# Transformer block: WKV gating, chunked memory attention, output projection, SiLU feed-forward

A Trainium2 kernel in Tile, and a series of changes to it. Each change is traced through the code, then its result is given.

The kernel first computes decays and gates, and runs the first bidirectional scans of `wkv` on the vector engine; the rest are traced inside the loop below and park their results in DRAM tiles. For two pairs of batches it then loops over head groups: `load_group` splits weights into float32r high and low parts, `values` and `project` form products in PSUM, and `attend` generators advance between those products, building a running `mem` per head. While `PE.fixed` is true, each product carries an edge to the product before it, so the tensor engine keeps the traced order. `project_out` multiplies finished heads by `wo`, adds the residual and gates `park2`. After `attn.close()` new pools hold the feed-forward phase, which accumulates into `x1`; slots and semaphores follow from the tracked reads and writes.

## The inputs

The reference program's inputs, by name, type and shape:

~~~text
x: float32 [4, 512, 512]
fside_BxSxS_0: float32 [4, 512, 512]
cond_512: float32 [4, 128]
L0_cond_w: float32 [512]
L0_cond_u: float32 [512]
L0_attn_Wq: float32 [512, 2048]
L0_attn_Wk: float32 [512, 2048]
L0_attn_Wv: float32 [512, 2048]
L0_attn_Wo: float32 [2048, 512]
L0_attn_betas: float32 [1, 16, 1, 128]
L0_cond2_w: float32 [512]
L0_cond2_u: float32 [512]
L0_ffn_W1: float32 [2048, 512]
L0_ffn_W2: float32 [512, 2048]
L0_ffn_W3: float32 [2048, 512]
~~~

## The kernel

This version passes the check below.

~~~python
import math
from contextlib import ExitStack, nullcontext
import concourse.bass as bass
import concourse.tile as tile
from concourse import mybir
from concourse._compat import with_exitstack
F32 = mybir.dt.float32
FR = mybir.dt.float32r
AF = mybir.ActivationFunctionType
ALU = mybir.AluOpType
AX = mybir.AxisListType
PSUM = bass.MemoryType.PSUM
DRAM = bass.MemoryType.DRAM
P = 128
NB, T, C = 4, 512, 512
NC = C // P
H = 16
NG = H // 2
NS = T // P
HID = 2048
DQ = 32
NH = HID // P
EXP30 = math.exp(30.0)
BIG = 3e38
EXP_LN_SET = 6
NJ = 16
NI = P // NJ
HB = 8
LATER = 150
STEP = 2
@with_exitstack
def tile_block(
    ctx: ExitStack,
    tc: tile.TileContext,
    xT: bass.AP,
    xB: bass.AP,
    fT: bass.AP,
    condT: bass.AP,
    cw: bass.AP,
    betas: bass.AP,
    wqk: bass.AP,
    wv: bass.AP,
    wo: bass.AP,
    w13: bass.AP,
    w2: bass.AP,
    had: bass.AP,
    eyes: bass.AP,
    mask: bass.AP,
    outT: bass.AP,
):
    nc = tc.nc
    V, S, G = nc.vector, nc.scalar, nc.gpsimd
    class Queue:
        fixed, last = False, None
        def put(self, r):
            if self.fixed and self.last is not None:
                tc.add_manual_dep(
                    r.ins,
                    self.last.name,
                    mybir.DependencyInfo(mybir.DependencyClass.NoSync, mybir.DependencyReason.DATA),
                    reason="order of the products",
                )
            self.last = r.ins
            return r
        def matmul(self, *a, **k):
            return self.put(nc.tensor.matmul(*a, **k))
        def transpose(self, *a, **k):
            return self.put(nc.tensor.transpose(*a, **k))
    PE = Queue()
    scale = 1.0 / math.sqrt(P)
    def dma(out, in_):
        nc.sync.dma_start(out=out, in_=in_)
    class later:
        def __init__(self, n):
            self.n = n
        def __enter__(self):
            self.p = tc.cur_priority
            tc.cur_priority = self.p + self.n
        def __exit__(self, *a):
            tc.cur_priority = self.p
    S.add_instruction(
        mybir.InstLoadActFuncSet(
            name=nc.get_next_instruction_name(), engine=S.engine, ins=[], outs=[], act_func_set_id=EXP_LN_SET
        )
    )
    const = ctx.enter_context(tc.tile_pool(name="const", bufs=1))
    dram = ctx.enter_context(tc.tile_pool(name="park", bufs=1, space=DRAM))
    park2 = dram.tile([NB, P, NC, 2, NS, P // 2], F32, name="park2")
    parka = dram.tile([NB, P, NC, T], F32, name="parka")
    parkx = dram.tile([NB, P, NC, T], F32, name="parkx")
    parky = dram.tile([NB, P, NC, T], F32, name="parky")
    parkw = dram.tile([NH, P, C // DQ, DQ], F32, name="parkw")
    parkh = dram.tile([C // DQ, P, NH, DQ], F32, name="parkh")
    parkb = dram.tile([2, H * P], F32, name="parkb")
    condt = const.tile([P, NB], F32, name="condt")
    dma(condt, condT)
    cws = const.tile([P, 4, NC], F32, name="cws")
    dma(cws, cw)
    eye = const.tile([P, 2, P], F32, name="eye")
    dma(eye, eyes)
    ident, perm = eye[:, 0, :], eye[:, 1, :]
    masks = const.tile([P, P], F32, name="masks")
    dma(masks, mask)
    hads = const.tile([P, P], F32, name="hads")
    dma(hads, had)
    ones = const.tile([P, P], F32, name="ones")
    V.memset(ones, 1.0)
    mz0 = const.tile([P, P + 1], F32, name="mz0")
    V.memset(mz0[:, 0:P], 0.0)
    V.memset(mz0[:, P : P + 1], -1.0 / P)
    def sigmoid(out, in_):
        S.activation(out, in_, AF.Exp, scale=-1.0)
        V.tensor_scalar(out, out, 1.0, None, ALU.add)
        V.reciprocal(out, out)
    tf = const.tile([P, NB], F32, name="tf")
    cb = const.tile([P, NB], F32, name="cb")
    hb = const.tile([P, NB], F32, name="hb")
    dec = const.tile([P, 2, NB, NC], F32, name="dec")
    rest = const.tile([P, 2, NB, NC], F32, name="rest")
    with tc.tile_pool(name="ini", bufs=1) as ini, tc.tile_pool(
        name="inip", bufs=1, space=PSUM
    ) as inip:
        ps = inip.tile([P, NB], F32, name="ps_tf")
        PE.matmul(ps, ones, condt, start=True, stop=True)
        sigmoid(tf, ps)
        row = ini.tile([16, P], F32, name="row")
        dma(row, betas)
        sg = ini.tile([16, P], F32, name="sg")
        sigmoid(sg, row)
        ng = ini.tile([16, P], F32, name="ng")
        om = ini.tile([16, P], F32, name="om")
        V.tensor_scalar(ng, sg, -1.0, None, ALU.mult)
        V.tensor_scalar(om, sg, -1.0, 1.0, ALU.mult, ALU.add)
        dma(parkb[0].rearrange("(h v) -> h v", v=P), ng)
        dma(parkb[1].rearrange("(h v) -> h v", v=P), om)
        V.tensor_scalar(cb, tf, -0.2, -0.8, ALU.mult, ALU.add)
        V.tensor_scalar(hb, tf, 0.5, 0.5, ALU.mult, ALU.add)
        ew = ini.tile([P, 2, NC], F32, name="ew")
        S.activation(ew, cws[:, 0:2, :], AF.Exp)
        S.activation(ew, ew, AF.Exp, scale=-1.0)
        for i in range(2):
            for b in range(NB):
                V.tensor_scalar(dec[:, i, b, :], ew[:, i, :], hb[:, b : b + 1], None, ALU.mult)
        lo = ini.tile([P, 2, NB, NC], F32, name="lo")
        V.tensor_scalar(lo, dec, -1.0, 1.0, ALU.mult, ALU.add)
        V.scalar_tensor_tensor(rest, dec, 1.0, lo, ALU.add, ALU.mult)
    def split(hi, lo, src, eng_hi, eng_lo):
        if eng_hi is S:
            S.copy(hi, src)
        else:
            eng_hi.tensor_copy(hi, src)
        eng_lo.tensor_tensor(lo, src, hi.bitcast(F32), ALU.subtract)
    attn = ExitStack()
    apool = attn.enter_context(tc.tile_pool(name="acts", bufs=1))
    cpool = attn.enter_context(tc.tile_pool(name="cond", bufs=1))
    def wkv(pool, b, c, which, done):
        dcol = dec[:, which, b, c : c + 1]
        d_bc = dcol.to_broadcast([P, T])
        kt = pool.tile([P, T], F32, name="kt")
        dma(kt, fT[b, :, c, :])
        e = pool.tile([P, T], F32, name="e")
        S.activation(e, kt, AF.Exp)
        eu = pool.tile([P, T], F32, name="eu")
        mark = S.activation(eu, kt, AF.Exp, bias=cws[:, 2 + which, c : c + 1])
        V.tensor_scalar(e, e, EXP30, None, ALU.min)
        ev = pool.tile([P, T], F32, name="ev")
        G.tensor_tensor(ev, e, kt, ALU.mult)
        last = pool.tile([P, 2], F32, name="last")
        for n, x in enumerate((e, ev)):
            V.tensor_tensor_scan(x, d_bc, x, 0.0, ALU.mult, ALU.add)
            V.tensor_tensor(last[:, n : n + 1], x[:, T - 1 : T], dcol, ALU.mult)
            S.mul(x, x, rest[:, which, b, c : c + 1])
            V.tensor_tensor_scan(x[:, ::-1], d_bc, x[:, ::-1], last[:, n : n + 1], ALU.mult, ALU.add)
        V.tensor_scalar(eu, eu, EXP30, None, ALU.min)
        G.tensor_tensor(e, e, eu, ALU.add)
        G.tensor_tensor(eu, eu, kt, ALU.mult)
        G.tensor_tensor(ev, ev, eu, ALU.add)
        done(ev, e, eu, kt)
        return mark.ins
    def ratio(num, den, y, b):
        S.activation(y, den, AF.Ln)
        S.activation(y, y, AF.Exp, scale=-1.0)
        G.tensor_tensor(den, den, y, ALU.mult)
        V.scalar_tensor_tensor(y, den, 2.0, y, ALU.subtract, ALU.mult)
        V.scalar_tensor_tensor(num, num, cb[:, b : b + 1], y, ALU.mult, ALU.mult)
    def cond1(pool, b, c, done):
        def fin(num, den, y, kt):
            xt = kt if pool is cpool else pool.tile([P, T], F32, name="xt")
            dma(xt, xT[b, :, c, :])
            S.activation(xt, xt, AF.Exp, scale=-1.0)
            G.tensor_scalar(xt, xt, 1.0, 1.0, ALU.add, ALU.mult)
            V.scalar_tensor_tensor(den, den, 1e-8, xt, ALU.max, ALU.mult)
            V.tensor_scalar(den, den, BIG, None, ALU.min)
            ratio(num, den, y, b)
            done(num)
        return wkv(pool, b, c, 0, fin)
    def cond2_pre(pool, b, c):
        def fin(num, den, y, kt):
            V.tensor_scalar(den, den, 1e-8, BIG, ALU.max, ALU.min)
            ratio(num, den, y, b)
            nv = num.rearrange("p (s half r) -> p s half r", s=NS, half=2)
            for half in range(2):
                dma(park2[b - b % 2 + half, :, c, b % 2], nv[:, :, half, :])
        return wkv(pool, b, c, 1, fin)
    def w2_products(pool, ps_pool, q):
        raw = pool.tile([P, NH, DQ], F32, name="w2raw")
        dma(raw, w2[q])
        ps = ps_pool.tile([P, NH, DQ], F32, name="big")
        nc.tensor.matmul(ps, hads, raw, start=True, stop=True)
        a = pool.tile([P, NH, DQ], F32, name="w2out")
        S.mul(a, ps, 1.0 / math.sqrt(HID))
        dma(parkh[q], a)
    def w2_sums(q):
        a = cpool.tile([P, NH, DQ], F32, name="kt")
        dma(a, parkh[q])
        o = cpool.tile([P, NH, DQ], F32, name="ev")
        for st in range(4):
            s = 1 << st
            av = a.rearrange("p (n two s) d -> p n two (s d)", two=2, s=s)
            ov = o.rearrange("p (n two s) d -> p n two (s d)", two=2, s=s)
            G.tensor_tensor(ov[:, :, 0], av[:, :, 0], av[:, :, 1], ALU.add)
            G.tensor_tensor(ov[:, :, 1], av[:, :, 0], av[:, :, 1], ALU.subtract)
            a, o = o, a
        dma(parkw[:, :, q, :].rearrange("j p d -> p j d"), a)
    wp = attn.enter_context(tc.tile_pool(name="w", bufs=1))
    jp = attn.enter_context(tc.tile_pool(name="job", bufs=2))
    pbig = attn.enter_context(tc.tile_pool(name="pbig", bufs=3, space=PSUM))
    psml = attn.enter_context(tc.tile_pool(name="psml", bufs=1, space=PSUM))
    def load_split(src, name, bufs):
        hi = wp.tile([P, 1024], FR, name=name + "hi", bufs=bufs)
        lo = wp.tile([P, 1024], FR, name=name + "lo", bufs=bufs)
        for i in range(2):
            raw = wp.tile([P, 512], F32, name="raw", bufs=2)
            dma(raw, src[:, bass.ts(i, 512)])
            split(hi[:, bass.ts(i, 512)], lo[:, bass.ts(i, 512)], raw, V, G)
        return hi, lo
    def load_group(g):
        ws = {}
        def qk(i):
            w = load_split(wqk[2 * g + i].rearrange("p a c k -> p (a c k)"), "qk", 3)
            ws[f"qk{i}"] = [t.rearrange("p (a c k) -> p a c k", a=2, c=NC) for t in w]
        qk(0)
        w = load_split(wv[g].rearrange("p c k -> p (c k)"), "v", 1)
        ws["v"] = [t.rearrange("p (c k) -> p c k", c=NC) for t in w]
        qk(1)
        for i, n in enumerate(("nbe", "omb")):
            t = wp.tile([P, 2 * P], F32, name=n, bufs=2)
            dma(t, parkb[i : i + 1, 256 * g : 256 * g + 256].to_broadcast([P, 256]))
            ws[n] = t.rearrange("p (h v) -> p h v", h=2)
        return ws
    def three(ps, pairs, first=True, last=True):
        n = 3 * len(pairs)
        i = 0
        for (lh, ll), (rh, rl) in pairs:
            for l, r in ((lh, rh), (lh, rl), (ll, rh)):
                PE.matmul(ps, l, r, start=first and i == 0, stop=last and i == n - 1)
                i += 1
    def values(ws, ahi, alo, out):
        vt = jp.tile([P, NS, 2, P + 1], F32, name="vt")
        vs = jp.tile([P, NS, 2, P], F32, name="vs")
        out += [vt, vs]
        G.memset(vt[:, :, :, P : P + 1], -1.0)
        whi, wlo = ws["v"]
        for tp in range(NS // 2):
            ps = pbig.tile([P, 2, 2, P], F32, name="big")
            for i in range(2):
                tsl = bass.ts(2 * tp + i, P)
                for c in range(NC):
                    three(
                        ps[:, i].rearrange("p h v -> p (h v)"),
                        [((ahi[:, c, tsl], alo[:, c, tsl]), (whi[:, c, :], wlo[:, c, :]))],
                        first=c == 0,
                        last=c == NC - 1,
                    )
                    if (i, c) in ((0, 2), (1, 1)):
                        yield
            S.copy(vt[:, 2 * tp : 2 * tp + 2, :, 0:P], ps)
            G.tensor_tensor(
                vs[:, 2 * tp : 2 * tp + 2],
                vt[:, 2 * tp : 2 * tp + 2, :, 0:P],
                ws["omb"][:, None, :, :].to_broadcast([P, 2, 2, P]),
                ALU.mult,
            )
            yield
    def project(ws, i, which, ahi, alo, out):
        whi, wlo = ws[f"qk{i}"]
        ps = pbig.tile([P, T], F32, name="big")
        for c in range(NC):
            for n, (l, r) in enumerate(((whi, ahi), (whi, alo), (wlo, ahi))):
                k = 3 * c + n
                PE.matmul(ps, l[:, which, c, :], r[:, c, :], start=k == 0, stop=k == 3 * NC - 1)
                if k in (3, 7):
                    yield
        full = jp.tile([P, T], F32, name="qk"[which] + "T")
        S.copy(full, ps)
        part = slice(P, T) if which == 0 else slice(0, T - P)
        sg = jp.tile([P, T - P], F32, name="qk"[which] + "s", bufs=3)
        S.activation(sg, full[:, part], AF.Exp)
        V.tensor_scalar(sg, sg, 1.0, None, ALU.min)
        V.scalar_tensor_tensor(sg, full[:, part], 1.0, sg, ALU.add, ALU.max)
        out += [full, sg.rearrange("p (s t) -> p s t", t=P)]
        yield
    def attend(ws, i, vt, vs, kT, ks, qT, qs, ohi, olo):
        yield
        sc = psml.tile([P, NS, P], F32, name="sc")
        for s in range(NS):
            PE.matmul(sc[:, s, :], qT[:, bass.ts(s, P)], kT[:, bass.ts(s, P)], start=True, stop=True)
        pr = jp.tile([P, NS, P], F32, name="pr")
        V.tensor_tensor(pr, sc, masks[:, None, :].to_broadcast([P, NS, P]), ALU.add)
        mx = jp.tile([P, NS], F32, name="mx")
        V.reduce_max(mx, pr, axis=AX.X)
        V.tensor_scalar(mx, mx, -scale, None, ALU.mult)
        sm = jp.tile([P, NS], F32, name="sm")
        for s in range(NS):
            S.activation(
                pr[:, s, :], pr[:, s, :], AF.Exp, bias=mx[:, s : s + 1], scale=scale, accum_out=sm[:, s : s + 1]
            )
        V.reciprocal(sm, sm)
        V.tensor_tensor(pr, pr, sm[:, :, None].to_broadcast([P, NS, P]), ALU.mult)
        kn_ps = psml.tile([P, NS - 1, P], F32, name="tr")
        for s in range(NS - 1):
            PE.transpose(kn_ps[:, s, :], ks[:, s, :], ident)
        kn = jp.tile([P, NS - 1, P], F32, name="kn")
        S.copy(kn, kn_ps)
        yield
        mem = mz0
        ams = []
        for s in range(NS):
            if s > 0:
                n = 2 if s < NS - 1 else 1
                qk_ps = psml.tile([P, 2, P + 1], F32, name="qk")
                if n == 2:
                    PE.matmul(qk_ps[:, 1, :], ks[:, s, :], mem, start=True, stop=True)
                PE.matmul(qk_ps[:, 0, :], qs[:, s - 1, :], mem, start=True, stop=True)
                rd = jp.tile([P, 2], F32, name="rd")
                V.reciprocal(rd[:, 0:n], qk_ps[:, 0:n, P])
                if n == 2:
                    V.scalar_tensor_tensor(
                        vt[:, s, i, 0:P], qk_ps[:, 1, 0:P], rd[:, 1:2], vt[:, s, i, 0:P], ALU.mult, ALU.add
                    )
                am = jp.tile([P, P], F32, name="am", bufs=6)
                V.scalar_tensor_tensor(am, qk_ps[:, 0, 0:P], rd[:, 0:1], ws["nbe"][:, i, :], ALU.mult, ALU.mult)
                ams.append(am)
                yield
            if s < NS - 1:
                up = psml.tile([P, P + 1], F32, name="up")
                PE.matmul(up, kn[:, s, :], vt[:, s, i, :], start=True, stop=True)
                new = jp.tile([P, P + 1], F32, name="mem", bufs=4)
                V.tensor_tensor(new, up, mem, ALU.add)
                mem = new
                yield
            if s == 1:
                pt_ps = psml.tile([P, NS, P], F32, name="tr")
                for t in range(NS):
                    PE.matmul(pt_ps[:, t, :], pr[:, t, :], perm, is_transpose=True, start=True, stop=True)
                pt = jp.tile([P, NS, P], F32, name="pt", bufs=1)
                S.copy(pt, pt_ps)
        yield "out"
        at = psml.tile([P, NS, P], F32, name="at")
        for s in range(NS):
            PE.matmul(at[:, s, :], vs[:, s, i, :], pt[:, s, :], start=True, stop=s == 0)
            if s > 0:
                PE.matmul(at[:, s, :], ams[s - 1], perm, is_transpose=True, start=False, stop=True)
        av = at.rearrange("p s (j i) -> p j s i", j=NJ)
        S.copy(ohi, av)
        V.tensor_tensor(olo, av, ohi.bitcast(F32), ALU.subtract)
    def project_out(k, ohi, olo):
        for c in range(NC):
            ps = pbig.tile([P, T], F32, name="big")
            for jq in range(4):
                raw = op.tile([P, 4, P], F32, name="wor", bufs=2)
                dma(raw, wo[c, jq])
                whi = op.tile([P, 4, P], FR, name="wohi", bufs=2)
                wlo = op.tile([P, 4, P], FR, name="wolo", bufs=2)
                split(whi, wlo, raw, V, G)
                for i in range(4):
                    three(
                        ps,
                        [((whi[:, i, :], wlo[:, i, :]), (ohi[:, 4 * jq + i], olo[:, 4 * jq + i]))],
                        first=jq == i == 0,
                        last=jq == i == 3,
                    )
                    yield
            xc = op.tile([P, T], F32, name="wor", bufs=2)
            dma(xc, xB[k, :, c, :])
            V.tensor_tensor(xc, xc, ps, ALU.add)
            dma(parkx[k, :, c, :], xc)
            S.activation(xc, xc, AF.Exp, scale=-1.0)
            S.activation(xc, xc, AF.Ln, bias=1.0)
            S.activation(xc, xc, AF.Exp, scale=-1.0)
            b2 = wp.tile([P, T], F32, name="raw", bufs=2)
            dma(b2, park2[k, :, c].rearrange("p b s r -> p (b s r)"))
            V.tensor_tensor(b2, b2, xc, ALU.mult)
            dma(parky[k, :, c, :], b2)
    def act_tiles():
        return (
            apool.tile([P, NC, T], FR, name="hi", bufs=2),
            apool.tile([P, NC, T], FR, name="lo", bufs=2),
        )
    acts = {}
    ws = load_group(0)
    with tc.tile_pool(name="start1", bufs=1) as s1, tc.tile_pool(name="start0", bufs=2) as s0, tc.tile_pool(
        name="startw", bufs=4
    ) as sw:
        for b in range(2):
            hi, lo = acts[b] = act_tiles()
            for c in range(NC):
                pool = (cpool, s1)[c % 2] if b else s0
                with tc.issue_after(mark) if b else nullcontext():
                    m = cond1(pool, b, c, lambda a: split(hi[:, c, :], lo[:, c, :], a, S, G))
                mark = mark if b else m
        with later(LATER):
            for q in range(C // DQ):
                w2_products(sw, pbig, q)
    op = attn.enter_context(tc.tile_pool(name="wo", bufs=1, reuse_waits="tile"))
    opool = attn.enter_context(tc.tile_pool(name="heads", bufs=1, reuse_waits="tile"))
    conds = [lambda b=b, c=c: cond2_pre(cpool, b, c) for b in range(2) for c in range(NC)]
    conds += [
        lambda b=b, c=c: cond1(cpool, b, c, lambda a: dma(parka[b, :, c, :], a)) for b in range(2, NB) for c in range(NC)
    ]
    conds += [lambda b=b, c=c: cond2_pre(cpool, b, c) for b in range(2, NB) for c in range(NC)]
    pend = []
    for q in range(C // DQ):
        pend += conds[:1] + [lambda q=q: w2_sums(q)] + conds[1:2]
        conds = conds[2:]
    chains = []
    def advance(stop=None):
        for ch in list(chains):
            ch["wait"] -= 1
            if ch["wait"] > 0 or (ch["part"] == stop and ch["at"] == "out"):
                continue
            try:
                ch["at"] = next(ch["gen"])
                ch["wait"] = STEP
            except StopIteration:
                chains.remove(ch)
    def run(gen, stop=None):
        for _ in gen:
            advance(stop)
    def flat(t):
        return t.rearrange("p j b s h i -> p j (b s h i)")
    waiting = None
    PE.fixed = True
    for pair in range(2):
        for half in range(2):
            k = 2 * pair + half
            ohi = opool.tile([P, NJ, 2, NS, HB, NI], FR, name="ohi")
            olo = opool.tile([P, NJ, 2, NS, HB, NI], FR, name="olo")
            for gg in range(HB // 2):
                g = half * HB // 2 + gg
                for n in range(2):
                    ahi, alo = acts[2 * pair + n]
                    if n == 1 and (pair, g) != (1, NG - 1):
                        nxt = load_group((g + 1) % NG)
                    v = []
                    run(values(ws, ahi, alo, v))
                    for i in range(2):
                        qk = []
                        run(project(ws, i, 1, ahi, alo, qk))
                        run(project(ws, i, 0, ahi, alo, qk))
                        o = (slice(None), slice(None), n, slice(None), 2 * gg + i, slice(None))
                        chains.append(dict(gen=attend(ws, i, *v, *qk, ohi[o], olo[o]), wait=STEP, at=None, part=k))
                        if pend:
                            with later(LATER):
                                pend.pop(0)()
                    if waiting:
                        while any(ch["part"] < k for ch in chains):
                            advance(k)
                        run(project_out(*waiting), k)
                        waiting = None
                    if pair == 0 and g == NG - 1:
                        hi, lo = acts[2 + n] = act_tiles()
                        for c in range(NC):
                            a = wp.tile([P, T], F32, name="raw", bufs=2)
                            dma(a, parka[2 + n, :, c, :])
                            split(hi[:, c, :], lo[:, c, :], a, V, G)
                ws = nxt
            waiting = (k, flat(ohi), flat(olo))
    while chains:
        advance()
    for _ in project_out(*waiting):
        pass
    PE.fixed = False
    attn.close()
    fp = ctx.enter_context(tc.tile_pool(name="ffn", bufs=2, reuse_waits="tile"))
    wf = ctx.enter_context(tc.tile_pool(name="wf", bufs=1, reuse_waits="tile"))
    xf = ctx.enter_context(tc.tile_pool(name="xf", bufs=1, reuse_waits="tile"))
    po = ctx.enter_context(tc.tile_pool(name="po", bufs=4, space=PSUM, reuse_waits="tile"))
    pg = ctx.enter_context(tc.tile_pool(name="pg", bufs=2, space=PSUM, reuse_waits="tile"))
    pl = ctx.enter_context(tc.tile_pool(name="pl", bufs=2, space=PSUM, reuse_waits="tile"))
    x1, acts = {}, {}
    for b in range(NB):
        hi = xf.tile([P, NC, T], FR, name=f"h{b}")
        lo = xf.tile([P, NC, T], FR, name=f"l{b}")
        x1[b] = xf.tile([P, NC, T], F32, name=f"y{b}")
        for c in range(NC):
            b2 = fp.tile([P, T], F32, name="b2")
            dma(b2, parky[b, :, c, :])
            split(hi[:, c, :], lo[:, c, :], b2, V, G)
        dma(x1[b], parkx[b])
        acts[b] = (hi, lo)
    GH = 2
    for g in range(NH // GH):
        w13s, w2s = [], []
        for k in range(GH):
            hc = g * GH + k
            raw = wf.tile([P, 2, NC, P], F32, name="raw13", bufs=2)
            dma(raw, w13[hc])
            hi = wf.tile([P, 2, NC, P], FR, name="w13hi", bufs=4)
            lo = wf.tile([P, 2, NC, P], FR, name="w13lo", bufs=4)
            split(hi, lo, raw, V, G)
            w13s.append((hi, lo))
            raw = wf.tile([P, NC, P], F32, name="raw2", bufs=2)
            dma(raw.rearrange("p q d -> p (q d)"), parkw[hc].rearrange("p q d -> p (q d)"))
            hi = wf.tile([P, NC, P], FR, name="w2hi", bufs=4)
            lo = wf.tile([P, NC, P], FR, name="w2lo", bufs=4)
            split(hi, lo, raw, V, G)
            w2s.append((hi, lo))
        for b in range(NB):
            ahi, alo = acts[b]
            hid = []
            for k in range(GH):
                whi, wlo = w13s[k]
                gp = pg.tile([P, T], F32, name="gp")
                three(gp, [((whi[:, 0, c, :], wlo[:, 0, c, :]), (ahi[:, c, :], alo[:, c, :])) for c in range(NC)])
                lp = pl.tile([P, T], F32, name="lp")
                three(lp, [((whi[:, 1, c, :], wlo[:, 1, c, :]), (ahi[:, c, :], alo[:, c, :])) for c in range(NC)])
                gs = fp.tile([P, T], F32, name="gs")
                S.activation(gs, gp, AF.Silu)
                V.tensor_tensor(gs, gs, lp, ALU.mult)
                hi = fp.tile([P, T], FR, name="hhi", bufs=4)
                lo = fp.tile([P, T], FR, name="hlo", bufs=4)
                split(hi, lo, gs, S, G)
                hid.append((hi, lo))
            for c in range(NC):
                op = po.tile([P, T], F32, name="op")
                three(op, [((w2s[k][0][:, c, :], w2s[k][1][:, c, :]), hid[k]) for k in range(GH)])
                V.tensor_tensor(x1[b][:, c, :], x1[b][:, c, :], op, ALU.add)
                if g == NH // GH - 1:
                    dma(outT[b, :, c, :], x1[b][:, c, :])
def kernel(**inputs):
    import numpy as np
    import concourse.bacc as bacc
    from concourse.bass_utils import run_bass_kernel_spmd
    a = {k: np.asarray(v) for k, v in inputs.items()}
    def chan(x):
        return x.transpose(0, 2, 1).reshape(NB, NC, P, T).transpose(0, 2, 1, 3)
    def blocked(x):
        x = x.reshape(2, 2, P, NC, NS, 2, P // 2)
        return x.transpose(0, 5, 2, 3, 1, 4, 6).reshape(NB, P, NC, T)
    def unblocked(y):
        y = y.reshape(2, 2, P, NC, 2, NS, P // 2)
        return y.transpose(0, 4, 2, 3, 5, 1, 6).reshape(NB, P, NC, T)
    def per_head(w):
        return w.reshape(NC, P, H, P).transpose(2, 1, 0, 3)
    def rows(w):
        return w.reshape(NH, P, NC, P).transpose(0, 3, 2, 1)
    hh = np.array([[1.0]], np.float32)
    for _ in range(7):
        hh = np.block([[hh, hh], [hh, -hh]])
    eye = np.eye(P, dtype=np.float32)
    tri = np.where(np.tril(np.ones((P, P), bool)), 0.0, -1e30).astype(np.float32)
    cols = [a[n].reshape(NC, P).T for n in ("L0_cond_w", "L0_cond2_w", "L0_cond_u", "L0_cond2_u")]
    arrays = {
        "xT": chan(a["x"]),
        "xB": blocked(chan(a["x"])),
        "fT": chan(a["fside_BxSxS_0"]),
        "condT": a["cond_512"].T,
        "cw": np.stack(cols, axis=1),
        "betas": a["L0_attn_betas"].reshape(H, P),
        "wqk": np.stack([per_head(a["L0_attn_Wq"]), per_head(a["L0_attn_Wk"])], axis=2),
        "wv": a["L0_attn_Wv"].reshape(NC, P, NG, 2 * P).transpose(2, 1, 0, 3),
        "wo": a["L0_attn_Wo"].reshape(4, 4, P, NC, P).transpose(3, 0, 2, 1, 4),
        "w13": np.stack([rows(a["L0_ffn_W1"]), rows(a["L0_ffn_W3"])], axis=2),
        "w2": a["L0_ffn_W2"].reshape(C // DQ, DQ, NH, P).transpose(0, 3, 2, 1),
        "had": hh,
        "eyes": np.stack([eye, eye[:, np.arange(P).reshape(NI, NJ).T.reshape(-1)]], axis=1),
        "mask": tri,
    }
    arrays = {k: np.ascontiguousarray(v) for k, v in arrays.items()}
    nc = bacc.Bacc("TRN2", target_bir_lowering=False, num_devices=1)
    args = {
        k: nc.dram_tensor(k, v.shape, mybir.dt.from_np(v.dtype), kind="ExternalInput").ap() for k, v in arrays.items()
    }
    args["outT"] = nc.dram_tensor("outT", (NB, P, NC, T), F32, kind="ExternalOutput").ap()
    with tile.TileContext(nc, schedule_with_timeline_sim=True) as tc:
        tile_block(tc, **args)
    r = run_bass_kernel_spmd(nc, [arrays], core_ids=[0])
    got = unblocked(np.asarray(r.results[0]["outT"]))
    return np.ascontiguousarray(got.transpose(0, 3, 2, 1).reshape(NB, T, C))
~~~

## The check

Each version is built for the chip and then run in the instruction-level simulator with its race detector on. The run must end, and the outputs must be finite and agree with the reference within bounds. A version can fail by a data race (a PSUM bank conflict among them), a semaphore race, a deadlock, NaN or inf, wrong values, a read of memory that it has not written, or a refusal by the build. The simulator fills memory that was never written with NaN and refuses most reads of bytes that still belong to an earlier tile. Tile gives a tile its slot at its first write; tiles of one tag take their slots in the order in which the code first writes them, while other ready work may be reordered; a deadlock over slots is found when the kernel is built.

## Change 1, to the kernel above

~~~diff
--- before.py
+++ after.py
@@ -27,6 +27,7 @@
 NI = P // NJ
 HB = 8
 LATER = 150
+GH = 2
 STEP = 2
 @with_exitstack
 def tile_block(
@@ -101,10 +102,6 @@
     ident, perm = eye[:, 0, :], eye[:, 1, :]
     masks = const.tile([P, P], F32, name="masks")
     dma(masks, mask)
-    hads = const.tile([P, P], F32, name="hads")
-    dma(hads, had)
-    ones = const.tile([P, P], F32, name="ones")
-    V.memset(ones, 1.0)
     mz0 = const.tile([P, P + 1], F32, name="mz0")
     V.memset(mz0[:, 0:P], 0.0)
     V.memset(mz0[:, P : P + 1], -1.0 / P)
@@ -120,6 +117,8 @@
     with tc.tile_pool(name="ini", bufs=1) as ini, tc.tile_pool(
         name="inip", bufs=1, space=PSUM
     ) as inip:
+        ones = ini.tile([P, P], F32, name="ones")
+        V.memset(ones, 1.0)
         ps = inip.tile([P, NB], F32, name="ps_tf")
         PE.matmul(ps, ones, condt, start=True, stop=True)
         sigmoid(tf, ps)
@@ -202,7 +201,7 @@
             for half in range(2):
                 dma(park2[b - b % 2 + half, :, c, b % 2], nv[:, :, half, :])
         return wkv(pool, b, c, 1, fin)
-    def w2_products(pool, ps_pool, q):
+    def w2_products(pool, ps_pool, hads, q):
         raw = pool.tile([P, NH, DQ], F32, name="w2raw")
         dma(raw, w2[q])
         ps = ps_pool.tile([P, NH, DQ], F32, name="big")
@@ -224,13 +223,14 @@
         dma(parkw[:, :, q, :].rearrange("j p d -> p j d"), a)
     wp = attn.enter_context(tc.tile_pool(name="w", bufs=1))
     jp = attn.enter_context(tc.tile_pool(name="job", bufs=2))
+    rp = attn.enter_context(tc.tile_pool(name="raw", bufs=1))
     pbig = attn.enter_context(tc.tile_pool(name="pbig", bufs=3, space=PSUM))
     psml = attn.enter_context(tc.tile_pool(name="psml", bufs=1, space=PSUM))
     def load_split(src, name, bufs):
         hi = wp.tile([P, 1024], FR, name=name + "hi", bufs=bufs)
         lo = wp.tile([P, 1024], FR, name=name + "lo", bufs=bufs)
         for i in range(2):
-            raw = wp.tile([P, 512], F32, name="raw", bufs=2)
+            raw = rp.tile([P, T], F32, name="raw", bufs=2)
             dma(raw, src[:, bass.ts(i, 512)])
             split(hi[:, bass.ts(i, 512)], lo[:, bass.ts(i, 512)], raw, V, G)
         return hi, lo
@@ -345,7 +345,7 @@
             if s < NS - 1:
                 up = psml.tile([P, P + 1], F32, name="up")
                 PE.matmul(up, kn[:, s, :], vt[:, s, i, :], start=True, stop=True)
-                new = jp.tile([P, P + 1], F32, name="mem", bufs=4)
+                new = jp.tile([P, P + 1], F32, name="mem", bufs=3)
                 V.tensor_tensor(new, up, mem, ALU.add)
                 mem = new
                 yield
@@ -372,7 +372,7 @@
                 dma(raw, wo[c, jq])
                 whi = op.tile([P, 4, P], FR, name="wohi", bufs=2)
                 wlo = op.tile([P, 4, P], FR, name="wolo", bufs=2)
-                split(whi, wlo, raw, V, G)
+                split(whi, wlo, raw, V, V)
                 for i in range(4):
                     three(
                         ps,
@@ -381,14 +381,14 @@
                         last=jq == i == 3,
                     )
                     yield
-            xc = op.tile([P, T], F32, name="wor", bufs=2)
+            xc = rp.tile([P, T], F32, name="raw", bufs=2)
             dma(xc, xB[k, :, c, :])
             V.tensor_tensor(xc, xc, ps, ALU.add)
             dma(parkx[k, :, c, :], xc)
             S.activation(xc, xc, AF.Exp, scale=-1.0)
             S.activation(xc, xc, AF.Ln, bias=1.0)
             S.activation(xc, xc, AF.Exp, scale=-1.0)
-            b2 = wp.tile([P, T], F32, name="raw", bufs=2)
+            b2 = rp.tile([P, T], F32, name="raw", bufs=2)
             dma(b2, park2[k, :, c].rearrange("p b s r -> p (b s r)"))
             V.tensor_tensor(b2, b2, xc, ALU.mult)
             dma(parky[k, :, c, :], b2)
@@ -410,8 +410,10 @@
                     m = cond1(pool, b, c, lambda a: split(hi[:, c, :], lo[:, c, :], a, S, G))
                 mark = mark if b else m
         with later(LATER):
+            hads = sw.tile([P, P], F32, name="hads", bufs=1)
+            dma(hads, had)
             for q in range(C // DQ):
-                w2_products(sw, pbig, q)
+                w2_products(sw, pbig, hads, q)
     op = attn.enter_context(tc.tile_pool(name="wo", bufs=1, reuse_waits="tile"))
     opool = attn.enter_context(tc.tile_pool(name="heads", bufs=1, reuse_waits="tile"))
     conds = [lambda b=b, c=c: cond2_pre(cpool, b, c) for b in range(2) for c in range(NC)]
@@ -471,13 +473,14 @@
                     if pair == 0 and g == NG - 1:
                         hi, lo = acts[2 + n] = act_tiles()
                         for c in range(NC):
-                            a = wp.tile([P, T], F32, name="raw", bufs=2)
+                            a = rp.tile([P, T], F32, name="raw", bufs=2)
                             dma(a, parka[2 + n, :, c, :])
                             split(hi[:, c, :], lo[:, c, :], a, V, G)
                 ws = nxt
             waiting = (k, flat(ohi), flat(olo))
     while chains:
         advance()
+    before = tc.cur_priority
     for _ in project_out(*waiting):
         pass
     PE.fixed = False
~~~

The change moves `ones` and `hads` into shorter-lived pools, puts all `raw` staging tiles and `xc` in a new pool `rp`, cuts `mem` from four slots to three, and splits `wo` wholly on the vector engine. Two things are to be checked: whether three `mem` slots suffice for the interleaved `attend` chains under the fixed product order, and whether two `raw` slots serve `xc`, `b2` and `load_split` without a cycle.

`attend` writes a `mem` in its steps 3, 5 and 7 and reads the last one in step 8. With `STEP = 2` these are advances 6, 10, 14 and 16 of a chain. `values` yields 6 times and each `project` 3 times, so chains start 6 and at least 12 advances apart by turns, and at most two hold live `mem` tiles at once. The writes come as A0, A1, B0, A2, B1, B2. In three slots A2 needs A0 free, B1 takes A1's slot, B2 takes A2's, and the next chain's first takes B0's. The last readers, the adds that make A1, A2 and B1 and the product at advance 16, all stand earlier in the code and in the product order. Three slots suffice.

`project_out` takes `raw` as `xc`, `b2`, `xc`, `b2`. The multiply `V.tensor_tensor(b2, b2, xc, ALU.mult)` and the `parky` DMA free each pair. Older `load_split` and `parka` tiles are freed by splits that wait for `values` and `project` products traced before `project_out`, and the next `load_group` follows it. No wait closes a circle.

Verdict: it passes the check.

Result: the version passed the check.

## Change 2, to the kernel above

~~~diff
--- before.py
+++ after.py
@@ -471,9 +471,8 @@
                     if pair == 0 and g == NG - 1:
                         hi, lo = acts[2 + n] = act_tiles()
                         for c in range(NC):
-                            a = wp.tile([P, T], F32, name="raw", bufs=2)
-                            dma(a, parka[2 + n, :, c, :])
-                            split(hi[:, c, :], lo[:, c, :], a, V, G)
+                            dma(lo[:, c, :], parka[2 + n, :, c, :].bitcast(FR))
+                            split(hi[:, c, :], lo[:, c, :], lo[:, c, :].bitcast(F32), V, G)
                 ws = nxt
             waiting = (k, flat(ohi), flat(olo))
     while chains:
~~~

The change reloads the second pair's activations from `parka` straight into `lo` and splits them in place, without the `raw` staging tile. Two things are to be checked: whether `split` has read the full values in `lo` for `hi` before `lo` is overwritten with the remainder, and whether the DMA, now the first write of `lo`, finds a slot whose earlier readers do not depend on it.

`split(hi[:, c, :], lo[:, c, :], lo[:, c, :].bitcast(F32), V, G)` first runs `eng_hi.tensor_copy(hi, src)` on the vector engine. The GpSimd subtract then writes `lo` from `src` and `hi`. It reads `hi`, so it waits for the copy, which has by then read all of `lo`. This place holds.

`act_tiles` gives `lo` two slots. At g = 7 the new tile takes the slot of `acts[n]`, whose last readers are `values` and `project` products of the same n, traced earlier and fed by tiles already loaded. No slot circle arises.

The DMA itself decides. `dma` calls `nc.sync.dma_start(out=out, in_=in_)`, `lo` is `FR`, and the source is `parka[2 + n, :, c, :].bitcast(FR)`. The Trainium skill, "DMA: Bandwidth & Descriptors", says that a float32r source is read as float32, so a float32r destination always casts, and that only GpSimd issues casting DMAs. The build refuses this line at its first trip, n = 0 and c = 0.

Verdict: the build refuses it.

Result: the version was refused by the build.

~~~text
ValueError: only gpsimd can initiate dmas that cast (dtypes that differ, or float32r to float32r), but attempted to cast in_=AP(tensor=Tile(name='parka_62', shape=VecI64([4, 128, 4, 512]), dtype=dt.float32r, base_partition=0, manual_sbuf_range=None, manual_base_name=None, donated_from=None), offset=524288, ap=[[2048, 128], [1, 512]], const_val=None, runtime_checks=(), dep_tracking_offset=None) to out=AP(tensor=Tile(name='lo_6000', shape=VecI64([128, 4, 512]), dtype=dt.float32r, base_partition=0, manual_sbuf_range=None, manual_base_name=None, donated_from=None), offset=0, ap=[[2048, 128], [1, 512]], const_val=None, runtime_checks=(), dep_tracking_offset=None)
  line 586, in kernel: tile_block(tc, **args)
  line 474, in tile_block: dma(lo[:, c, :], parka[2 + n, :, c, :].bitcast(FR))
  line 72, in dma: nc.sync.dma_start(out=out, in_=in_)
~~~

## Change 3, to the kernel above

~~~diff
--- before.py
+++ after.py
@@ -226,22 +226,19 @@
     jp = attn.enter_context(tc.tile_pool(name="job", bufs=2))
     pbig = attn.enter_context(tc.tile_pool(name="pbig", bufs=3, space=PSUM))
     psml = attn.enter_context(tc.tile_pool(name="psml", bufs=1, space=PSUM))
-    def load_split(src, name, bufs):
-        hi = wp.tile([P, 1024], FR, name=name + "hi", bufs=bufs)
-        lo = wp.tile([P, 1024], FR, name=name + "lo", bufs=bufs)
-        for i in range(2):
-            raw = wp.tile([P, 512], F32, name="raw", bufs=2)
-            dma(raw, src[:, bass.ts(i, 512)])
-            split(hi[:, bass.ts(i, 512)], lo[:, bass.ts(i, 512)], raw, V, G)
+    def load_split(pool, name, shape, src, bufs):
+        hi = pool.tile([P, *shape], FR, name=name + "hi", bufs=bufs)
+        lo = pool.tile([P, *shape], FR, name=name + "lo", bufs=bufs)
+        raw = lo.bitcast(F32)
+        dma(raw, src)
+        split(hi, lo, raw, V, G)
         return hi, lo
     def load_group(g):
         ws = {}
         def qk(i):
-            w = load_split(wqk[2 * g + i].rearrange("p a c k -> p (a c k)"), "qk", 3)
-            ws[f"qk{i}"] = [t.rearrange("p (a c k) -> p a c k", a=2, c=NC) for t in w]
+            ws[f"qk{i}"] = load_split(wp, "qk", [2, NC, P], wqk[2 * g + i], 3)
         qk(0)
-        w = load_split(wv[g].rearrange("p c k -> p (c k)"), "v", 1)
-        ws["v"] = [t.rearrange("p (c k) -> p c k", c=NC) for t in w]
+        ws["v"] = load_split(wp, "v", [NC, 2 * P], wv[g], 1)
         qk(1)
         for i, n in enumerate(("nbe", "omb")):
             t = wp.tile([P, 2 * P], F32, name=n, bufs=2)
@@ -368,11 +365,7 @@
         for c in range(NC):
             ps = pbig.tile([P, T], F32, name="big")
             for jq in range(4):
-                raw = op.tile([P, 4, P], F32, name="wor", bufs=2)
-                dma(raw, wo[c, jq])
-                whi = op.tile([P, 4, P], FR, name="wohi", bufs=2)
-                wlo = op.tile([P, 4, P], FR, name="wolo", bufs=2)
-                split(whi, wlo, raw, V, G)
+                whi, wlo = load_split(op, "wo", [4, P], wo[c, jq], 3)
                 for i in range(4):
                     three(
                         ps,
@@ -381,7 +374,7 @@
                         last=jq == i == 3,
                     )
                     yield
-            xc = op.tile([P, T], F32, name="wor", bufs=2)
+            xc = op.tile([P, T], F32, name="xc", bufs=1)
             dma(xc, xB[k, :, c, :])
             V.tensor_tensor(xc, xc, ps, ALU.add)
             dma(parkx[k, :, c, :], xc)
@@ -504,18 +497,8 @@
         w13s, w2s = [], []
         for k in range(GH):
             hc = g * GH + k
-            raw = wf.tile([P, 2, NC, P], F32, name="raw13", bufs=2)
-            dma(raw, w13[hc])
-            hi = wf.tile([P, 2, NC, P], FR, name="w13hi", bufs=4)
-            lo = wf.tile([P, 2, NC, P], FR, name="w13lo", bufs=4)
-            split(hi, lo, raw, V, G)
-            w13s.append((hi, lo))
-            raw = wf.tile([P, NC, P], F32, name="raw2", bufs=2)
-            dma(raw.rearrange("p q d -> p (q d)"), parkw[hc].rearrange("p q d -> p (q d)"))
-            hi = wf.tile([P, NC, P], FR, name="w2hi", bufs=4)
-            lo = wf.tile([P, NC, P], FR, name="w2lo", bufs=4)
-            split(hi, lo, raw, V, G)
-            w2s.append((hi, lo))
+            w13s.append(load_split(wf, "w13", [2, NC, P], w13[hc], 4))
+            w2s.append(load_split(wf, "w2", [NC, C // DQ // NC, DQ], parkw[hc].rearrange("p (c q) d -> p c q d", c=NC), 4))
         for b in range(NB):
             ahi, alo = acts[b]
             hid = []
@@ -534,7 +517,13 @@
                 hid.append((hi, lo))
             for c in range(NC):
                 op = po.tile([P, T], F32, name="op")
-                three(op, [((w2s[k][0][:, c, :], w2s[k][1][:, c, :]), hid[k]) for k in range(GH)])
+                three(
+                    op,
+                    [
+                        ([w[:, c].rearrange("p q d -> p (q d)") for w in w2s[k]], hid[k])
+                        for k in range(GH)
+                    ],
+                )
                 V.tensor_tensor(x1[b][:, c, :], x1[b][:, c, :], op, ALU.add)
                 if g == NH // GH - 1:
                     dma(outT[b, :, c, :], x1[b][:, c, :])
~~~

The change makes `load_split` a general helper that loads float32 data into `lo` through a bitcast and splits in place, and uses it for attention, output and feed-forward weights. Two things are to be checked: whether the build accepts the F32 DMA into `lo` bytes that float32r products later read, and whether the single `vlo` slot, now first written by DMA, is released by `values` without a cycle.

`raw = lo.bitcast(F32)` and `dma(raw, src)` join two float32 sides, so the DMA casts nothing. `split` then copies `hi` from `raw`, and the GpSimd subtract writes `lo` itself as `FR`, after the copy because it reads `hi`. The products read what the subtract wrote. The next `vlo` DMA waits for the current group's `values` at n = 1; those products need only weights and activations already loaded, so no circle closes.

What decides is the room. Per partition `const` holds 3.47 KiB, `acts` 32 and `cond` 8.03. `w` keeps 40: qk 24, v 8, `nbe` and `omb` 4, and `raw` 4, which `b2` and `a` still use. `job` holds 47.375. `wo` now holds three `wohi` and three `wolo` slots of 2 KiB and one `xc`, 14 in place of 12. That is 144.875 KiB, and `heads` needs 64 for `ohi` and `olo`, in all 208.875. The Trainium skill, "SBUF — State Buffer", leaves about 208, so the build cannot place `heads`.

Verdict: the build refuses it.

Result: the version was refused by the build.

~~~text
ValueError: Not enough space for pool "heads" with 64 kb per partition, max_allocated=0 in MemoryType.SB. There was 62.96875 kb per partition left
  Pool allocated at kernel.py:409
  line 576, in kernel: tile_block(tc, **args)
~~~

## Change 4, on top of change 1

~~~diff
--- before.py
+++ after.py
@@ -27,7 +27,6 @@
 NI = P // NJ
 HB = 8
 LATER = 150
-GH = 2
 STEP = 2
 @with_exitstack
 def tile_block(
@@ -223,14 +222,13 @@
         dma(parkw[:, :, q, :].rearrange("j p d -> p j d"), a)
     wp = attn.enter_context(tc.tile_pool(name="w", bufs=1))
     jp = attn.enter_context(tc.tile_pool(name="job", bufs=2))
-    rp = attn.enter_context(tc.tile_pool(name="raw", bufs=1))
     pbig = attn.enter_context(tc.tile_pool(name="pbig", bufs=3, space=PSUM))
     psml = attn.enter_context(tc.tile_pool(name="psml", bufs=1, space=PSUM))
     def load_split(src, name, bufs):
         hi = wp.tile([P, 1024], FR, name=name + "hi", bufs=bufs)
         lo = wp.tile([P, 1024], FR, name=name + "lo", bufs=bufs)
         for i in range(2):
-            raw = rp.tile([P, T], F32, name="raw", bufs=2)
+            raw = wp.tile([P, 512], F32, name="raw", bufs=2)
             dma(raw, src[:, bass.ts(i, 512)])
             split(hi[:, bass.ts(i, 512)], lo[:, bass.ts(i, 512)], raw, V, G)
         return hi, lo
@@ -368,11 +366,11 @@
         for c in range(NC):
             ps = pbig.tile([P, T], F32, name="big")
             for jq in range(4):
-                raw = op.tile([P, 4, P], F32, name="wor", bufs=2)
+                raw = op.tile([P, 4, P], F32, name="wor", bufs=3)
                 dma(raw, wo[c, jq])
                 whi = op.tile([P, 4, P], FR, name="wohi", bufs=2)
                 wlo = op.tile([P, 4, P], FR, name="wolo", bufs=2)
-                split(whi, wlo, raw, V, V)
+                split(whi, wlo, raw, V, G)
                 for i in range(4):
                     three(
                         ps,
@@ -381,14 +379,14 @@
                         last=jq == i == 3,
                     )
                     yield
-            xc = rp.tile([P, T], F32, name="raw", bufs=2)
+            xc = wp.tile([P, T], F32, name="raw", bufs=2)
             dma(xc, xB[k, :, c, :])
             V.tensor_tensor(xc, xc, ps, ALU.add)
             dma(parkx[k, :, c, :], xc)
             S.activation(xc, xc, AF.Exp, scale=-1.0)
             S.activation(xc, xc, AF.Ln, bias=1.0)
             S.activation(xc, xc, AF.Exp, scale=-1.0)
-            b2 = rp.tile([P, T], F32, name="raw", bufs=2)
+            b2 = wp.tile([P, T], F32, name="raw", bufs=2)
             dma(b2, park2[k, :, c].rearrange("p b s r -> p (b s r)"))
             V.tensor_tensor(b2, b2, xc, ALU.mult)
             dma(parky[k, :, c, :], b2)
@@ -473,14 +471,13 @@
                     if pair == 0 and g == NG - 1:
                         hi, lo = acts[2 + n] = act_tiles()
                         for c in range(NC):
-                            a = rp.tile([P, T], F32, name="raw", bufs=2)
+                            a = wp.tile([P, T], F32, name="raw", bufs=2)
                             dma(a, parka[2 + n, :, c, :])
                             split(hi[:, c, :], lo[:, c, :], a, V, G)
                 ws = nxt
             waiting = (k, flat(ohi), flat(olo))
     while chains:
         advance()
-    before = tc.cur_priority
     for _ in project_out(*waiting):
         pass
     PE.fixed = False
~~~

The change removes pool `rp`, moves staging tiles and `xc` to `raw` in `wp`, gives `wor` three slots, and puts the `wo` remainder back on GpSimd, keeping three `mem` slots. Two things are to be checked: whether the attention pools fit in SBUF with the third `wor` slot, and whether three `mem` slots suffice for the interleaved `attend` chains under the fixed product order.

Per partition `const` holds 2.47 KiB without `hads` and `ones`, `acts` 32, `cond` 8.03, `w` 40 with two `raw` slots, and `job` 46.84 with three `mem` slots of 544 bytes. `wo` holds 6 for `wor` and 4 each for `wohi` and `wolo`, and `heads` 64. The sum is 207.34 KiB, under the 208 that 224 less 16 of descriptor scratch leaves. The only call on `wor` says `bufs=3`, since `xc` uses `raw`.

Each chain steps on every second `advance`. It writes `mem` at its advances 6, 10 and 14 and reads the last at 16. The second head's chain starts 6 advances after the first, the next pair at least 12 later, so the writes run A0, A1, B0, A2, B1, B2. When A2 is written, only A1 and B0 still have readers; when B1 is written, only B0. At most three tiles live at once, and every reader that frees a slot precedes the write that takes it, in the code and in the product order.

Verdict: it passes the check.

Result: the version passed the check.

## Change 5, on top of change 1

~~~diff
--- before.py
+++ after.py
@@ -492,7 +492,7 @@
     pg = ctx.enter_context(tc.tile_pool(name="pg", bufs=2, space=PSUM, reuse_waits="tile"))
     pl = ctx.enter_context(tc.tile_pool(name="pl", bufs=2, space=PSUM, reuse_waits="tile"))
     x1, acts = {}, {}
-    for b in range(NB):
+    def block(b):
         hi = xf.tile([P, NC, T], FR, name=f"h{b}")
         lo = xf.tile([P, NC, T], FR, name=f"l{b}")
         x1[b] = xf.tile([P, NC, T], F32, name=f"y{b}")
@@ -502,23 +502,30 @@
             split(hi[:, c, :], lo[:, c, :], b2, V, G)
         dma(x1[b], parkx[b])
         acts[b] = (hi, lo)
-    GH = 2
+    def ffn_weights(hc):
+        raw = wf.tile([P, 2, NC, P], F32, name="raw13", bufs=2)
+        dma(raw, w13[hc])
+        h13 = wf.tile([P, 2, NC, P], FR, name="w13hi", bufs=4)
+        l13 = wf.tile([P, 2, NC, P], FR, name="w13lo", bufs=4)
+        split(h13, l13, raw, V, G)
+        raw = wf.tile([P, NC, P], F32, name="raw2", bufs=2)
+        dma(raw.rearrange("p q d -> p (q d)"), parkw[hc].rearrange("p q d -> p (q d)"))
+        h2 = wf.tile([P, NC, P], FR, name="w2hi", bufs=4)
+        l2 = wf.tile([P, NC, P], FR, name="w2lo", bufs=4)
+        split(h2, l2, raw, V, G)
+        return (h13, l13), (h2, l2)
+    after = tc.cur_priority
+    tc.cur_priority = before
+    block(0)
+    nxt = [ffn_weights(hc) for hc in range(GH)]
+    block(1)
+    block(2)
+    tc.cur_priority = max(after, tc.cur_priority)
+    block(3)
     for g in range(NH // GH):
-        w13s, w2s = [], []
-        for k in range(GH):
-            hc = g * GH + k
-            raw = wf.tile([P, 2, NC, P], F32, name="raw13", bufs=2)
-            dma(raw, w13[hc])
-            hi = wf.tile([P, 2, NC, P], FR, name="w13hi", bufs=4)
-            lo = wf.tile([P, 2, NC, P], FR, name="w13lo", bufs=4)
-            split(hi, lo, raw, V, G)
-            w13s.append((hi, lo))
-            raw = wf.tile([P, NC, P], F32, name="raw2", bufs=2)
-            dma(raw.rearrange("p q d -> p (q d)"), parkw[hc].rearrange("p q d -> p (q d)"))
-            hi = wf.tile([P, NC, P], FR, name="w2hi", bufs=4)
-            lo = wf.tile([P, NC, P], FR, name="w2lo", bufs=4)
-            split(hi, lo, raw, V, G)
-            w2s.append((hi, lo))
+        w13s, w2s = zip(*nxt)
+        if g < NH // GH - 1:
+            nxt = [ffn_weights((g + 1) * GH + k) for k in range(GH)]
         for b in range(NB):
             ahi, alo = acts[b]
             hid = []
~~~

The change loads feed-forward weights one group ahead through `ffn_weights` and gives the first weights and blocks 0 to 2 the priority recorded before the last `project_out`. Two things are to be checked: whether the advanced loads and splits wait for the `parkx`, `parky` and `parkw` writes and for attention memory they reuse, and whether four slots of each weight tag hold both groups without a cycle.

`parkx`, `parky` and `parkw` are tiles, so a read waits for the writes traced before it, whatever its priority. `block(0)` to `block(2)` read rows that `project_out` wrote for k = 0, 1 and 2, each in the half that followed; only `block(3)` reads the last one's rows. The 16 `w2_sums` stand among the 40 entries of `pend`, and the first 40 of the 64 head passes each pop one, so all are traced before `ffn_weights`. `attn.close()` precedes the pools `fp`, `wf` and `xf`. A new tile waits for the last reader of the attention memory under it, and no attention instruction reads a feed-forward tile.

Each weight tag has four slots and a group fills `GH = 2`. At trip g the loads for g + 1 need the two slots of g − 1, whose readers are products of the trip before. Trip g's own products need only weights loaded one trip earlier. The `raw13` and `raw2` slots are freed by splits into those weight slots. No wait leads back.

Verdict: it passes the check.

Result: the version passed the check.

## Change 6, to the kernel above

~~~diff
--- before.py
+++ after.py
@@ -202,7 +202,7 @@
             for half in range(2):
                 dma(park2[b - b % 2 + half, :, c, b % 2], nv[:, :, half, :])
         return wkv(pool, b, c, 1, fin)
-    def w2_products(pool, ps_pool, q):
+    def w2_products(pool, ps_pool, hads, q):
         raw = pool.tile([P, NH, DQ], F32, name="w2raw")
         dma(raw, w2[q])
         ps = ps_pool.tile([P, NH, DQ], F32, name="big")
@@ -372,7 +372,7 @@
                 dma(raw, wo[c, jq])
                 whi = op.tile([P, 4, P], FR, name="wohi", bufs=2)
                 wlo = op.tile([P, 4, P], FR, name="wolo", bufs=2)
-                split(whi, wlo, raw, V, G)
+                split(whi, wlo, raw, V, V)
                 for i in range(4):
                     three(
                         ps,
@@ -381,7 +381,7 @@
                         last=jq == i == 3,
                     )
                     yield
-            xc = op.tile([P, T], F32, name="wor", bufs=2)
+            xc = wp.tile([P, T], F32, name="raw", bufs=2)
             dma(xc, xB[k, :, c, :])
             V.tensor_tensor(xc, xc, ps, ALU.add)
             dma(parkx[k, :, c, :], xc)
@@ -410,8 +410,10 @@
                     m = cond1(pool, b, c, lambda a: split(hi[:, c, :], lo[:, c, :], a, S, G))
                 mark = mark if b else m
         with later(LATER):
+            hads = sw.tile([P, P], F32, name="hads", bufs=1)
+            dma(hads, had)
             for q in range(C // DQ):
-                w2_products(sw, pbig, q)
+                w2_products(sw, pbig, hads, q)
     op = attn.enter_context(tc.tile_pool(name="wo", bufs=1, reuse_waits="tile"))
     opool = attn.enter_context(tc.tile_pool(name="heads", bufs=1, reuse_waits="tile"))
     conds = [lambda b=b, c=c: cond2_pre(cpool, b, c) for b in range(2) for c in range(NC)]
~~~

The change loads a second `hads` in pool `sw` for `w2_products`, runs both halves of the `wo` split on the vector engine, and takes `xc` from the tag `raw` of `wp`. Two things are to be checked: whether two `raw` slots serve `xc`, `b2` and `load_split` without a cycle, and whether the `hads` in `sw` is loaded before, and kept through, all the `w2_products` matmuls.

`project_out` takes `raw` tiles as `xc`, `b2` for each of four c. The two fill both slots until `V.tensor_tensor(b2, b2, xc, ALU.mult)`. The next `xc` waits for that multiply and the next `b2` for the `parky` DMA; both stand earlier. The first two wait for the splits of the tiles before them. A `load_split` split may wait for a v or qk slot, which `values` and `project` at n = 1 free, and `project_out` is traced after these, at n = 0 of the next group. The `attend` chains advanced meanwhile take no `raw`. No circle closes.

`dma(hads, had)` writes the one `hads` tile of `sw`. Each of the 16 `w2_products` calls reads it, as its parameter, in `nc.tensor.matmul(ps, hads, raw, start=True, stop=True)`, so each waits for the DMA. The tag has one slot and one `tile()` call, and `w2raw` and `w2out` have their own slots. Later pools take that memory only behind the last matmul.

Verdict: it passes the check.

Result: the version passed the check.

## Change 7, to the kernel above

~~~diff
--- before.py
+++ after.py
@@ -226,22 +226,19 @@
     jp = attn.enter_context(tc.tile_pool(name="job", bufs=2))
     pbig = attn.enter_context(tc.tile_pool(name="pbig", bufs=3, space=PSUM))
     psml = attn.enter_context(tc.tile_pool(name="psml", bufs=1, space=PSUM))
-    def load_split(src, name, bufs):
-        hi = wp.tile([P, 1024], FR, name=name + "hi", bufs=bufs)
-        lo = wp.tile([P, 1024], FR, name=name + "lo", bufs=bufs)
-        for i in range(2):
-            raw = wp.tile([P, 512], F32, name="raw", bufs=2)
-            dma(raw, src[:, bass.ts(i, 512)])
-            split(hi[:, bass.ts(i, 512)], lo[:, bass.ts(i, 512)], raw, V, G)
+    def load_split(pool, name, shape, src, bufs):
+        hi = pool.tile([P, *shape], FR, name=name + "hi", bufs=bufs)
+        lo = pool.tile([P, *shape], FR, name=name + "lo", bufs=bufs)
+        raw = lo.bitcast(F32)
+        dma(lo, src.bitcast(FR))
+        split(hi, lo, raw, V, G)
         return hi, lo
     def load_group(g):
         ws = {}
         def qk(i):
-            w = load_split(wqk[2 * g + i].rearrange("p a c k -> p (a c k)"), "qk", 3)
-            ws[f"qk{i}"] = [t.rearrange("p (a c k) -> p a c k", a=2, c=NC) for t in w]
+            ws[f"qk{i}"] = load_split(wp, "qk", [2, NC, P], wqk[2 * g + i], 3)
         qk(0)
-        w = load_split(wv[g].rearrange("p c k -> p (c k)"), "v", 1)
-        ws["v"] = [t.rearrange("p (c k) -> p c k", c=NC) for t in w]
+        ws["v"] = load_split(wp, "v", [NC, 2 * P], wv[g], 1)
         qk(1)
         for i, n in enumerate(("nbe", "omb")):
             t = wp.tile([P, 2 * P], F32, name=n, bufs=2)
@@ -368,11 +365,7 @@
         for c in range(NC):
             ps = pbig.tile([P, T], F32, name="big")
             for jq in range(4):
-                raw = op.tile([P, 4, P], F32, name="wor", bufs=2)
-                dma(raw, wo[c, jq])
-                whi = op.tile([P, 4, P], FR, name="wohi", bufs=2)
-                wlo = op.tile([P, 4, P], FR, name="wolo", bufs=2)
-                split(whi, wlo, raw, V, G)
+                whi, wlo = load_split(op, "wo", [4, P], wo[c, jq], 3)
                 for i in range(4):
                     three(
                         ps,
@@ -381,14 +374,14 @@
                         last=jq == i == 3,
                     )
                     yield
-            xc = op.tile([P, T], F32, name="wor", bufs=2)
+            xc = op.tile([P, T], F32, name="xc", bufs=2)
             dma(xc, xB[k, :, c, :])
             V.tensor_tensor(xc, xc, ps, ALU.add)
             dma(parkx[k, :, c, :], xc)
             S.activation(xc, xc, AF.Exp, scale=-1.0)
             S.activation(xc, xc, AF.Ln, bias=1.0)
             S.activation(xc, xc, AF.Exp, scale=-1.0)
-            b2 = wp.tile([P, T], F32, name="raw", bufs=2)
+            b2 = op.tile([P, T], F32, name="xc", bufs=2)
             dma(b2, park2[k, :, c].rearrange("p b s r -> p (b s r)"))
             V.tensor_tensor(b2, b2, xc, ALU.mult)
             dma(parky[k, :, c, :], b2)
@@ -471,9 +464,8 @@
                     if pair == 0 and g == NG - 1:
                         hi, lo = acts[2 + n] = act_tiles()
                         for c in range(NC):
-                            a = wp.tile([P, T], F32, name="raw", bufs=2)
-                            dma(a, parka[2 + n, :, c, :])
-                            split(hi[:, c, :], lo[:, c, :], a, V, G)
+                            dma(lo[:, c, :], parka[2 + n, :, c, :].bitcast(FR))
+                            split(hi[:, c, :], lo[:, c, :], lo[:, c, :].bitcast(F32), V, G)
                 ws = nxt
             waiting = (k, flat(ohi), flat(olo))
     while chains:
@@ -494,9 +486,8 @@
         lo = xf.tile([P, NC, T], FR, name=f"l{b}")
         x1[b] = xf.tile([P, NC, T], F32, name=f"y{b}")
         for c in range(NC):
-            b2 = fp.tile([P, T], F32, name="b2")
-            dma(b2, parky[b, :, c, :])
-            split(hi[:, c, :], lo[:, c, :], b2, V, G)
+            dma(lo[:, c, :], parky[b, :, c, :].bitcast(FR))
+            split(hi[:, c, :], lo[:, c, :], lo[:, c, :].bitcast(F32), V, G)
         dma(x1[b], parkx[b])
         acts[b] = (hi, lo)
     GH = 2
@@ -504,18 +495,8 @@
         w13s, w2s = [], []
         for k in range(GH):
             hc = g * GH + k
-            raw = wf.tile([P, 2, NC, P], F32, name="raw13", bufs=2)
-            dma(raw, w13[hc])
-            hi = wf.tile([P, 2, NC, P], FR, name="w13hi", bufs=4)
-            lo = wf.tile([P, 2, NC, P], FR, name="w13lo", bufs=4)
-            split(hi, lo, raw, V, G)
-            w13s.append((hi, lo))
-            raw = wf.tile([P, NC, P], F32, name="raw2", bufs=2)
-            dma(raw.rearrange("p q d -> p (q d)"), parkw[hc].rearrange("p q d -> p (q d)"))
-            hi = wf.tile([P, NC, P], FR, name="w2hi", bufs=4)
-            lo = wf.tile([P, NC, P], FR, name="w2lo", bufs=4)
-            split(hi, lo, raw, V, G)
-            w2s.append((hi, lo))
+            w13s.append(load_split(wf, "w13", [2, NC, P], w13[hc], 4))
+            w2s.append(load_split(wf, "w2", [NC, C // DQ // NC, DQ], parkw[hc].rearrange("p (c q) d -> p c q d", c=NC), 4))
         for b in range(NB):
             ahi, alo = acts[b]
             hid = []
@@ -534,7 +515,13 @@
                 hid.append((hi, lo))
             for c in range(NC):
                 op = po.tile([P, T], F32, name="op")
-                three(op, [((w2s[k][0][:, c, :], w2s[k][1][:, c, :]), hid[k]) for k in range(GH)])
+                three(
+                    op,
+                    [
+                        ([w[:, c].rearrange("p q d -> p (q d)") for w in w2s[k]], hid[k])
+                        for k in range(GH)
+                    ],
+                )
                 V.tensor_tensor(x1[b][:, c, :], x1[b][:, c, :], op, ALU.add)
                 if g == NH // GH - 1:
                     dma(outT[b, :, c, :], x1[b][:, c, :])
~~~

The change drops most raw staging tiles, loading weights and activations into `lo` with float32r DMAs and splitting in place, and gives `xc` and `b2` a tag `xc`. Two things are to be checked: whether each DMA leaves full float32 bits in `lo` that `split` reads for `hi` before overwriting them, and whether the single `vlo` slot, now first written by DMA, is released by `values` without a cycle.

`load_split` makes `lo` an `FR` tile, and `dma(lo, src.bitcast(FR))` views the source as `FR` too. The helper issues `nc.sync.dma_start(out=out, in_=in_)`. A DMA reads a float32r source as float32, so a float32r destination makes it a cast, though both views carry the same dtype name. Casting DMAs belong to GpSimd; the sync queue cannot issue one. `split` reads `raw = lo.bitcast(F32)` for `hi` before the subtract overwrites `lo`, since the subtract reads `hi`, but the DMA that has to fill `lo` is not legal.

The `vlo` slot closes no circle. The next group's `vlo` waits for `values` at n = 1, whose products need only the current weights and activations.

The first such load is in `ws = load_group(0)`, at `qk(0)`. The same cast stands in the `parka` and `parky` loads into `lo[:, c, :]` and in the feed-forward `load_split` calls, all traced later. The build refuses at `dma(lo, src.bitcast(FR))`.

Verdict: the build refuses it.

Result: the version was refused by the build.

~~~text
ValueError: only gpsimd can initiate dmas that cast (dtypes that differ, or float32r to float32r), but attempted to cast in_=AP(tensor=DRamTensorHandle(name='wqk', shape=VecI64([16, 128, 2, 4, 128]), dtype=dt.float32r, base_partition=0, manual_sbuf_range=None, manual_base_name=None, donated_from=None), offset=0, ap=[[1024, 128], [512, 2], [128, 4], [1, 128]], const_val=None, runtime_checks=(), dep_tracking_offset=None) to out=AP(tensor=Tile(name='qklo_148', shape=VecI64([128, 2, 4, 128]), dtype=dt.float32r, base_partition=0, manual_sbuf_range=None, manual_base_name=None, donated_from=None), offset=0, ap=[[1024, 128], [512, 2], [128, 4], [1, 128]], const_val=None, runtime_checks=(), dep_tracking_offset=None)
  line 240, in load_group: qk(0)
  line 239, in qk: ws[f"qk{i}"] = load_split(wp, "qk", [2, NC, P], wqk[2 * g + i], 3)
[cut]
~~~

## Change 8, to the kernel above

~~~diff
--- before.py
+++ after.py
@@ -120,6 +120,8 @@
     with tc.tile_pool(name="ini", bufs=1) as ini, tc.tile_pool(
         name="inip", bufs=1, space=PSUM
     ) as inip:
+        ones = ini.tile([P, P], F32, name="ones")
+        V.memset(ones, 1.0)
         ps = inip.tile([P, NB], F32, name="ps_tf")
         PE.matmul(ps, ones, condt, start=True, stop=True)
         sigmoid(tf, ps)
@@ -345,7 +347,7 @@
             if s < NS - 1:
                 up = psml.tile([P, P + 1], F32, name="up")
                 PE.matmul(up, kn[:, s, :], vt[:, s, i, :], start=True, stop=True)
-                new = jp.tile([P, P + 1], F32, name="mem", bufs=4)
+                new = jp.tile([P, P + 1], F32, name="mem", bufs=3)
                 V.tensor_tensor(new, up, mem, ALU.add)
                 mem = new
                 yield
@@ -381,7 +383,7 @@
                         last=jq == i == 3,
                     )
                     yield
-            xc = op.tile([P, T], F32, name="wor", bufs=2)
+            xc = wp.tile([P, T], F32, name="raw", bufs=2)
             dma(xc, xB[k, :, c, :])
             V.tensor_tensor(xc, xc, ps, ALU.add)
             dma(parkx[k, :, c, :], xc)
~~~

The change fills a second `ones` tile in pool `ini` for the first matmul, cuts `mem` from four slots to three, and takes `xc` from the tag `raw` of `wp`. Two things are to be checked: whether three `mem` slots suffice for the interleaved `attend` chains under the fixed product order, and whether two `raw` slots serve `xc`, `b2` and `load_split` without a cycle.

A `mem` is read at the next s by the products into `qk_ps` and, below s = 3, by the add that makes its successor. A chain writes three, at its advances 6, 10 and 14, and last reads one at 16. Two `project` runs, six advances, part the heads of one n; twelve or more part the pairs. The writes run A0, A1, B0, A2, B1, B2. A2 at 14 reuses A0, last read at 10; B1 at 16 reuses A1, last read at 14; B2 at 20 reuses A2, last read at 16. The products keep that order, so three slots suffice.

`xc` and `b2` hold both `raw` slots until the multiply and the `parky` DMA, which stand before the next c. The `load_split` and `parka` tiles they replace are freed by splits behind `values` and `project` products traced before `project_out`; the next `load_group` is traced after it. No circle closes. The new `ones` is filled by `V.memset` and read inside `ini`.

Verdict: it passes the check.

Result: the version passed the check.
